# A change to a kernel

A Trainium2 kernel in raw Bass. Each change is traced through the code before it is run; then its result is given, and at the end why.

## The inputs

From the reference program:

~~~python
kernel_name = 'mk_xattn_seq_d4_seqx_r8_01e98c'
~~~

The reference program's inputs, by name, type and shape:

~~~text
x: float32 [16, 128, 256]
ctx_1024: float32 [16, 128, 128]
pos_1xS: int32 [1, 128]
mask_BxS_ik0: int32 [16, 128]
mask_BxS2_bk0: bool [16, 128]
L0_xattn_W_mem: float32 [256, 128]
L0_xattn_W_gate: float32 [256, 512]
L0_xattn_b_gate: float32 [256]
L0_xattn_norm_w: float32 [256]
L1_xattn_ln_in_w: float32 [256]
L1_xattn_ln_post_attn_w: float32 [256]
L1_xattn_ln_post_cross_w: float32 [256]
L1_xattn_v_qkv: float32 [256, 768]
L1_xattn_l_qkv: float32 [256, 768]
L1_xattn_v_dense: float32 [256, 256]
L1_xattn_l_dense: float32 [256, 256]
L1_xattn_cq_w: float32 [256, 128]
L1_xattn_ckv_w: float32 [128, 256]
L1_xattn_cdense_w: float32 [128, 256]
L1_xattn_v_gate: float32 [256, 688]
L1_xattn_v_up: float32 [256, 688]
L1_xattn_v_down: float32 [688, 256]
L1_xattn_l_gate: float32 [256, 688]
L1_xattn_l_up: float32 [256, 688]
L1_xattn_l_down: float32 [688, 256]
L2_xattn_ln_q_g: float32 [256]
L2_xattn_ln_q_b: float32 [256]
L2_xattn_Wq: float32 [256, 1024]
L2_xattn_Wkv: float32 [128, 2048]
L2_xattn_Wo: float32 [1024, 256]
L2_xattn_attn_gate: float32 [1]
L2_xattn_ln_ff_g: float32 [256]
L2_xattn_ln_ff_b: float32 [256]
L2_xattn_W1: float32 [256, 1024]
L2_xattn_W2: float32 [1024, 256]
L2_xattn_ff_gate: float32 [1]
L3_xattn_ln_q_g: float32 [256]
L3_xattn_ln_q_b: float32 [256]
L3_xattn_Wq: float32 [256, 1024]
L3_xattn_Wkv: float32 [128, 2048]
L3_xattn_Wo: float32 [1024, 256]
L3_xattn_attn_gate: float32 [1]
L3_xattn_ln_ff_g: float32 [256]
L3_xattn_ln_ff_b: float32 [256]
L3_xattn_W1: float32 [256, 1024]
L3_xattn_W2: float32 [1024, 256]
L3_xattn_ff_gate: float32 [1]
~~~

## The kernel

This version passes the check below. Parts that the changes do not touch are left out, as marked.

~~~python
from contextlib import ExitStack
import numpy as np
import concourse.bass as bass
from concourse import mybir
F32 = mybir.dt.float32
F32R = mybir.dt.float32r
BF16 = mybir.dt.bfloat16
I32 = mybir.dt.int32
U8 = mybir.dt.uint8
ALU = mybir.AluOpType
ACT = mybir.ActivationFunctionType
AX_X = mybir.AxisListType.X
P = 128
B = 16
D = 256
DC = D // P
ROWS = 2
UNITS = 2
ITERS = B // (ROWS * UNITS)
TOK = ROWS * P
BANKS = 8
BANK = 512
HEADS = 16
QUAD = 4
GROUPS = HEADS // QUAD
HD1 = D // HEADS
HDC = P // HEADS
HD2 = 64
INNER = HEADS * HD2
IC = INNER // P
# ... lines 31 to 34 left out
TAIL = P // 2
PRODUCTS = 3
# ... lines 37 to 42 left out
P_RING = 4
PT_RING = 2
SKEW_T = 2
SKEW_O = 3
def layout(parts):
    table, at = {}, 0
# ... lines 49 to 60 left out
THIRD = W1B_COLS // 3
# ... lines 62 to 66 left out
PIECE = 512
VEC = {n: DC * i for i, n in enumerate(
    ["self_w", "cross_w", "mlp_w", "q_g2", "q_b2", "ff_g2", "ff_b2", "q_g3", "q_b3", "ff_g3", "ff_b3"])}
A_, B_ = range(UNITS)
def here(*steps):
    return [(s, 0) for s in steps]
def ahead(*steps):
    return [(s, 1) for s in steps]
def attention(streams):
    groups = [(kind, u, b, g) for kind, u in streams for b in range(ROWS) for g in range(GROUPS)]
# ... lines 77 to 90 stand in the diff
    filled = [list(slot) for slot in slots]
    for steps, first, last in sides:
        n = last - first + 1
        for i, s in enumerate(steps):
            if s[0]:
                filled[first + i * n // len(steps)].append(s)
    return [s for slot in filled for s in slot]
# ... lines 98 to 105 left out
def pre_attn2(u):
    keys_and_values = [s for j in range(IC // 2) for s in (("k2", u, j), ("v2", u, j // 2, j % 2))]
    return [("nT2", u), ("mrow", u)] + keys_and_values + [("q2", u, j) for j in range(IC // 2)]
# ... lines 109 to 118 left out
def steps_self(norms, pre):
# ... lines 120 to 123 left out
        for slot, steps in ((0, [("ck", u), ("cv", u), ("mask", u, 0), keys[0]]), (1, [keys[1], ("maskedT", u, 0)]),
                            (2, [("mask", u, 1)]), (3, [keys[2], ("maskedT", u, 1)]),
                            (4, [("dense", u), ("norm_cross", u)]), (5, [("scale_cross", u), keys[3]]),
                            (6, [("nT", u)]), (7, [("cq", u)])):
            sides.append((here(*steps), (u + 1) * n + slot, (u + 1) * n + slot))
    end = 4 * n + SKEW_O - 1
# ... lines 130 to 142 left out
def steps_mlp1(norms, pre):
    def hidden(u):
        steps = []
# ... lines 146 to 150 left out
    return weave([here(s) for s in hidden(A_) + hidden(B_) + [("down", A_), ("down", B_)]],
                 (here(*pre_mlp1(B_)), 3, 4),
                 (ahead(*norms[0:2]), h, h + 4),
                 (ahead(*norms[2:3]), 2 * h, 2 * h),
                 (here(("end", A_), ("end", B_)), 2 * h, 2 * h + 1),
                 (ahead(*pre[:2]), 2 * h, 2 * h),
# ... lines 157 to 180 stand in the diff
        return [("w1", u, j) for j in range(F2C // 2)]
    h = F2C // 2
    return weave([here(s) for s in hidden(A_) + hidden(B_) + [("w2", A_), ("w2", B_)]],
                 (here(*pre_ff2(B_)), 0, 0),
                 (ahead(*norms), 1, 2 * h - 2),
# ... lines 186 to 190 left out
EVENTS = {
# ... lines 192 to 194 left out
    "norm_self": "stats aggr square mean eps pow rstd", "norm_mlp": "stats aggr square mean eps pow rstd",
    "norm_cross": "stats aggr square mean eps rstd", "norm_q": "stats aggr eps rstd",
    "norm_ff": "stats aggr eps rstd", **{f"scale_{norm}": "xn" for norm in ("self", "cross", "mlp", "q", "ff")}, "spread": "done",
    "xvT": "mm copied", "xlT": "mm copied", "qk": "mm halves sum", "v1": "mm copied", "qT": "mm copied",
    "kT": "mm flat", "scores": "mm max exp", "turn": "mm copied", "values": "mm rinv normed",
# ... lines 200 to 206 stand in the diff
EVENTS = {kind: events.split() for kind, events in EVENTS.items()}
EMPTIED = {k: e[-1] for k, e in EVENTS.items() if e} | {"qk": "halves", "nT2": "wide", "w1": "gelu", "up1": "product"}
LAST = {"cdense", "down", "wo", "w2"}
class Phase:
    def __init__(self, index, before):
        self.index = index
        self.layer, self.weave, norm, pre = PLAN[index]
        self.norms = [(f"{kind}_{norm}", u) for u in range(UNITS) for kind in ("norm", "scale")] if norm else []
        self.pre = pre(A_)
# ... lines 216 to 219 left out
        self.of_kind, self.place = {}, {}
# ... lines 221 to 223 left out
        if index in (3, 5):
# ... lines 225 to 229 left out
        self.base = dict(before)
        self.after = {k: before.get(k, 0) + ITERS * self.of_kind.get(k, 0) for k in {*before, *self.of_kind}}
        kinds = ("round", "split", "finish")
        for kind in kinds:
            for i, piece in enumerate(self.once):
# ... lines 235 to 242 stand in the diff
        self.bank = {s: i % BANKS for i, s in enumerate(jobs)}
    def count(self, step, event, it):
        kind = step[0]
        before = PRIME.get((kind, event), 0) + self.base.get(kind, 0)
        return it * self.of_kind[kind] + (before + self.place[step] + 1)
    def earlier(self, step, n):
        same = sorted((s for s in self.place if s[0] == step[0]), key=self.place.get)
        at = self.place[step] - n
        return same[at % len(same)], -(at // len(same))
PHASES = []
for _i in range(len(PLAN)):
    PHASES.append(Phase(_i, PHASES[-1].after if PHASES else {}))
def between(ph):
# ... lines 256 to 260 left out
    steps = [(ph, 0, s) if early else (old, ITERS - 1, s) for s, early in old.weave(ph.norms, ph.pre)]
    once = [(ph, 0, s) for s in ph.once]
    if ph.index == 2:
        of_a, of_b = (steps.index((old, ITERS - 1, ("scores", "cross", u, ROWS - 1, GROUPS - 1))) for u in range(UNITS))
        thirds = [[s for s in once if s[2][2] // 6 == n] for n in range(3)]
        return (steps[:of_a + 1] + spread(steps[of_a + 1:of_b + 1], thirds[0])
                + spread(steps[of_b + 1:], thirds[1]) + thirds[2])
    if ph.index in (3, 5):
        if ph.index == 3:
# ... lines 270 to 276 stand in the diff
    return spread(steps, once)
def spread(steps, more):
    out, done = [], 0
    for i, s in enumerate(steps):
        n = len(more) * (i + 1) // len(steps)
        out += [s] + more[done:n]
        done = n
    return out
PRIME = {(k, EMPTIED[k]): max(ph.of_kind.get(k, 0) for ph in PHASES) for k in EMPTIED}
# ... lines 286 to 289 left out
def build(nc, dram, out):
    with ExitStack() as ctx:
        def sb(name, shape, dt=F32):
            return ctx.enter_context(nc.sbuf_tensor(name, shape, dt))
# ... lines 294 to 299 left out
        sems = {}
        for kind, events in EVENTS.items():
            for e in events:
                sems[kind, e] = ctx.enter_context(nc.semaphore(f"{kind}_{e}"))
# ... lines 304 to 322 left out
        ctxT = [sb(f"ctxT{u}", [P, TOK]) for u in range(UNITS)]
        xn = [sb_twin(f"xn{u}", [P, ROWS, EXPERTS, D]) for u in range(UNITS)]
        xT = [sb_twin(f"xT{u}", [P, EXPERTS, DC, TOK]) for u in range(UNITS)]
        hT = [sb_twin(f"hT{u}", [P, 12 * TOK]) for u in range(UNITS)]
        kbd = [sb_twin(f"kbd{u}", [P, IC * ROWS * 2 * P]) for u in range(UNITS)]
# ... lines 328 to 333 stand in the diff
        rsum0 = sb("rsum0", [P, UNITS, ROWS])
        rinv0 = sb("rinv0", [P, UNITS, ROWS])
        stats = sb("stats", [P, UNITS, ROWS, 6])
        aggr = sb("aggr", [P, UNITS, ROWS, 2])
        ms = sb("ms", [P, UNITS, 4, ROWS])
# ... lines 339 to 354 left out
        media = p_ring[2][:, :].bitcast(U8)
# ... lines 356 to 360 left out
        ps = [ctx.enter_context(nc.psum_tensor(f"bank{k}", [P, BANK], F32)) for k in range(BANKS)]
        mrow = [kbd[u][:, IC * TOK:IC * TOK + TOK // 2].bitcast(BF16).rearrange("p (b t) -> p b t", b=ROWS)
# ... lines 363 to 374 left out
        def piece(s):
            name, i = s[1:]
            part = slice(i * PIECE, (i + 1) * PIECE)
            if name == "experts":
                third, at = divmod(i, 6)
                end = min((at + 1) * PIECE, THIRD)
                if third < 2:
                    low = kbd[third][:, at * PIECE:end]
                else:
                    low = v[at // 3][:, at % 3 * PIECE:at % 3 * PIECE + end - at * PIECE]
# ... lines 385 to 398 left out
        def down_weights(n):
            at = n * D
            low = v[0][:, at:at + D] if at < PRODUCTS * PIECE else v[1][:, at - PRODUCTS * PIECE:at - PRODUCTS * PIECE + D]
# ... lines 402 to 415 left out
            at = 0 if e == 2 else f % 2 * TOK
            return [h[:, at:at + TOK] for h in pair]
        def x_low(u, c):
            return xn[u][:, c, 1, :]
# ... lines 420 to 430 stand in the diff
        for u in range(UNITS):
            w = View()
            h = hT[u]
            w.qT1 = h[:, 0:512].rearrange("p (b c t) -> p b c t", b=ROWS, c=DC)
# ... lines 435 to 449 left out
            w.xT0 = h[:, 0:512].rearrange("p (c t) -> p c t", c=DC)
            w.memT = h[:, 512:1024].rearrange("p (c t) -> p c t", c=DC)
            w.mixT = h[:, 1024:1536].rearrange("p (b c t) -> p b c t", b=ROWS, c=DC)
            w.mem = kbd[u][:, 0:512].rearrange("p (b d) -> p b d", b=ROWS)
# ... lines 454 to 462 stand in the diff
            return bass.ds(it * (UNITS * ROWS) + u * ROWS, ROWS)
        def row(it, u, b):
            return bass.ds(it * (UNITS * ROWS) + (u * ROWS + b), 1)
        def after(ph, it, step, event, back=0):
            return sems[step[0], event], ph.count(step, event, it - back)
        def split(ph, name, i):
            return sems["finish", "hi"], PRIME["finish", "hi"] + ph.base.get("finish", 0) + ph.place["finish", name, i] + 1
# ... lines 470 to 473 left out
        def run(eng, stages, ready=None):
# ... lines 475 to 494 left out
        def _(sp):
# ... lines 496 to 507 left out
            for dst, src in ((consts, "consts"), (pos_i, "pos"), (tt, "tt"), (media, "media")):
                part = dram[src].broadcast_to([P, B * P]) if src == "media" else dram[src]
# ... lines 510 to 519 left out
            for ph in PHASES:
# ... lines 521 to 529 left out
                if ph.index == 1:
# ... lines 531 to 534 left out
                    for e in range(EXPERTS):
                        for i, name in enumerate(("gate", "up")):
                            given = dram["w1b"][:, (2 * e + i) * GIVEN1B:(2 * e + i + 1) * GIVEN1B]\
                                .rearrange("p (c n) -> p c n", c=DC)
                            side = (0 if i != e else 1) * TAIL
# ... lines 540 to 576 left out
        def _(pe):
            def mm(dst, lhsT, rhs, first, last):
                return pe.matmul(dst, lhsT, rhs, start=first, stop=last)
# ... lines 580 to 583 left out
            def turn(s, dst_of, blocks):
                bank = ps[dst_of]
                for i, src in enumerate(blocks):
                    t = pe.transpose(bank[:, i * P:(i + 1) * P], src, ident[:])
                t.then_inc(sems[s[0], "mm"], 1)
# ... lines 589 to 594 left out
                t.then_inc(sems[s[0], "mm"], 1)
# ... lines 596 to 600 left out
                t.then_inc(sems[s[0], "mm"], 1)
# ... lines 602 to 610 left out
                t.then_inc(sems[s[0], "mm"], 1)
# ... lines 612 to 620 left out
                t.then_inc(sems[s[0], "mm"], 1)
# ... lines 622 to 633 left out
                t.then_inc(sems[s[0], "mm"], 1)
# ... lines 635 to 638 left out
            def qk(ph, it, s, bank):
# ... lines 640 to 646 left out
                t.then_inc(sems[s[0], "mm"], 1)
            def v1(ph, it, s, bank):
# ... lines 649 to 654 left out
                t.then_inc(sems[s[0], "mm"], 1)
            def qkT(ph, it, s, bank):
                u, at = s[1], 0 if s[0] == "qT" else D
                pe.wait_ge(*after(ph, it, ("qk", u, ROWS - 1), "sum"))
                turn(s, ph.bank[s], [qk_of(u, b)[:, at + c * P:at + (c + 1) * P] for b in range(ROWS) for c in range(DC)])
            def scores(ph, it, s, bank):
# ... lines 661 to 663 left out
                if kind == "self":
                    pe.wait_ge(*after(ph, it, ("qT", u), "copied"))
                    pe.wait_ge(*after(ph, it, ("spread", kind, u, b, g // 2), "done"))
                    mm(bank[:, :], ident16[:, :], causal16[:, :].unsqueeze(1).broadcast_to([P, QUAD, P]), True, False)
                    t = mm(bank[:, :], w.qT1[:, b, g // 2, :], w.k1[:, b, heads, :], False, True)
                elif kind == "cross":
                    pe.wait_ge(*after(ph, it, ("cq", u), "copied"))
                    pe.wait_ge(*after(ph, it, ("spread", kind, u, b, g // 2), "done"))
                    t = mm(bank[:, :], w.cqT[:, b * P:(b + 1) * P], w.k1[:, b, heads, :], True, True)
                t.then_inc(sems[s[0], "mm"], 1)
            def scores_of_pairs(ph, it, s):
# ... lines 675 to 677 left out
                pe.wait_ge(*after(ph, it, ("q2", u, g + 1), "copied"))
                pe.wait_ge(*after(ph, it, ("k2", u, g + 1), "copied"))
                pe.wait_ge(*after(ph, it, ("mrow", u), "done"))
# ... lines 681 to 683 left out
                at = slice(b * P, (b + 1) * P)
                for j in range(QUAD):
                    m = g // 2 * QUAD + j
                    for bank, part in halves:
                        t = mm(bank[:, j * P:(j + 1) * P], w.qT2[part, m, at], w.k2[part, m, at], False, j == QUAD - 1)
# ... lines 689 to 708 stand in the diff
                pe.wait_ge(*after(ph, it, ("mask", u, b), "done"))
                turn(s, ph.bank[s], [xn[u][:, b, e, c * P:(c + 1) * P] for e in range(EXPERTS) for c in range(DC)])
            def dense(ph, it, s, bank):
                u = s[1]
                for b in range(ROWS):
                    pe.wait_ge(*after(ph, it, ("maskedT", u, b), "copied"))
# ... lines 715 to 718 left out
                t.then_inc(sems[s[0], "mm"], 1)
            def nT(ph, it, s, bank):
                u = s[1]
                pe.wait_ge(*after(ph, it, ({1: "scale_cross", 3: "scale_q", 5: "scale_q", 4: "scale_ff", 6: "scale_ff"}[ph.index], u), "xn"))
                turn(s, ph.bank[s], [xn[u][:, b, 0, c * P:(c + 1) * P] for c in range(DC) for b in range(ROWS)])
            def cq(ph, it, s, bank):
                u = s[1]
                pe.wait_ge(*after(ph, it, ("nT", u), "copied"))
                for c in range(DC):
                    t = mm(bank[:, 0:TOK], weight(w_att, W1A, "cq")[:, c, :], xT[u][:, 0, c, :], c == 0, c == DC - 1)
                t.then_inc(sems[s[0], "mm"], 1)
# ... lines 730 to 735 left out
            def cv(ph, it, s, bank):
# ... lines 737 to 740 left out
                t.then_inc(sems[s[0], "mm"], 1)
# ... lines 742 to 751 left out
                t.then_inc(sems[s[0], "mm"], 1)
            def hidden1(ph, it, s, bank):
# ... lines 754 to 760 left out
                for k in range(2):
# ... lines 762 to 766 left out
                    w, low = weight(w_ff, W1B, f"{of}{x}"), expert_low(of, x)
                    part = slice(n * P, (n + 1) * P)
# ... lines 769 to 771 left out
                t.then_inc(sems[s[0], "mm"], 1)
            def down(ph, it, s, bank):
# ... lines 774 to 776 left out
                for b in range(ROWS):
                    part = slice(b * P, (b + 1) * P)
# ... lines 779 to 781 left out
                t.then_inc(sems[s[0], "mm"], 1)
            def q2(ph, it, s, bank):
                u, j = s[1:]
                pe.wait_ge(*after(ph, it, ("nT2", u), "lo"))
                if j == 0:
                    pe.wait_ge(*split(ph, "q", 3))
                for k in range(2):
                    part = slice((2 * j + k) * P, (2 * j + k + 1) * P)
# ... lines 790 to 793 left out
                t.then_inc(sems[s[0], "mm"], 1)
# ... lines 795 to 802 left out
                t.then_inc(sems[s[0], "mm"], 1)
            def v2(ph, it, s, bank):
                u, b, j = s[1:]
                at = INNER + j * BANK
                mm(bank[:, :], ctxT[u][:, b * P:(b + 1) * P], weight(w_att, W2A, "kv")[:, 0, at:at + BANK],
# ... lines 808 to 815 stand in the diff
                pe.wait_ge(*split(ph, "o", 3))
                for b in range(ROWS):
                    for m in range(IC):
                        low = b * INNER + m * P
# ... lines 820 to 822 left out
                t.then_inc(sems[s[0], "mm"], 1)
            def w1(ph, it, s, bank):
                u, j = s[1:]
                pe.wait_ge(*after(ph, it, ("nT2", u), "lo"))
                if j == 0:
                    pe.wait_ge(*split(ph, "w", 3))
                for k in range(2):
                    part = slice((2 * j + k) * P, (2 * j + k + 1) * P)
# ... lines 831 to 834 left out
                t.then_inc(sems[s[0], "mm"], 1)
            def w2(ph, it, s, bank):
                u = s[1]
                pe.wait_ge(*after(ph, it, ("w1", u, F2C // 2 - 1), "lo"))
                pe.wait_ge(*split(ph, "w", 7))
                for b in range(ROWS):
                    for f in range(F2C):
                        part = slice(b * P, (b + 1) * P)
# ... lines 843 to 845 left out
                t.then_inc(sems[s[0], "mm"], 1)
            stages = dict(memT=memT, mem=mem, score0=score0, turn0=turn0, mix0=mix0, mixT=mixT, gate0=gate0,
                          xvT=expertT, xlT=expertT, xvT2=expertT,
                          xlT2=expertT, qk=qk, v1=v1, qT=qkT, kT=qkT, scores=scores, turn=turn_p,
                          values=values, maskedT=maskedT, dense=dense, nT=nT, nT2=nT, cq=cq, ck=ck, cv=cv, coT=coT,
                          cdense=cdense, gate1=hidden1, up1=hidden1, down=down, q2=q2, k2=k2, v2=v2, oT2=oT2,
                          wo=wo, w1=w1, w2=w2)
# ... lines 853 to 906 left out
        def _(dve):
            def copy(ph, it, s, dst, src):
                dve.wait_ge(*after(ph, it, s, "mm"))
                dve.tensor_copy(dst, src).then_inc(sems[s[0], "copied"], 1)
# ... lines 911 to 920 left out
                dve.reciprocal(rinv0[:, u, :], rsum0[:, u, :]).then_inc(sems[s[0], "rinv"], 1)
# ... lines 922 to 924 left out
                                       rinv0[:, u, :].unsqueeze(2).broadcast_to([P, ROWS, D]), ALU.mult).then_inc(sems[s[0], "normed"], 1)
# ... lines 926 to 929 left out
            def spread(ph, it, s, of):
# ... lines 931 to 940 left out
            def out0(ph, it, s, bank):
# ... lines 942 to 957 left out
            def scale(ph, it, s, bank):
                which, u = s[0][len("scale_"):], s[1]
                dve.wait_ge(*after(ph, it, ("norm_" + which, u), "rstd"))
                if which == "mlp":
                    dve.wait_ge(*after(ph, it, ("up1", u, 1, PRODUCTS), "mm", back=1))
                elif which == "cross":
                    dve.wait_ge(*after(ph, it, ("maskedT", u, ROWS - 1), "mm"))
                else:
                    dve.wait_ge(*after(ph, it, ("nT" if which == "self" else "nT2", u), "mm", back=1))
                if ph.index == 3 and isinstance(it, int) and it == 0:
                    dve.wait_ge(*after(PHASES[2], ITERS - 1, ("up1", u, 1, PRODUCTS), "mm"))
# ... lines 969 to 979 left out
            def qk(ph, it, s, bank):
# ... lines 981 to 989 left out
                dve.tensor_tensor(by_sin[:, :, 0:half], heads[:, :, half:HD1],
                                  rope[:, 1:2, 0:half].broadcast_to([P, n, half]), ALU.mult)
                dve.tensor_tensor(by_sin[:, :, half:HD1], heads[:, :, 0:half],
                                       rope[:, 1:2, half:HD1].broadcast_to([P, n, half]), ALU.mult).then_inc(sems[s[0], "halves"], 1)
            def scores(ph, it, s, bank):
# ... lines 995 to 1001 stand in the diff
                i = ph.place[s]
                w = head_width(kind) + 1
                r = bank[:, 0:QUAD * w].rearrange("p (h w) -> p h w", w=w)
                dve.wait_ge(*after(ph, it, s, "mm"))
                dve.reciprocal(rinv[:, i % 2, :], r[:, :, w - 1]).then_inc(sems[s[0], "rinv"], 1)
                dve.wait_ge(*after(ph, it, s, "rinv"))
                dve.tensor_tensor(out_of(kind, u, b, g), r[:, :, 0:w - 1],
                                       rinv[:, i % 2, :].unsqueeze(2).broadcast_to([P, QUAD, w - 1]), ALU.mult).then_inc(sems[s[0], "normed"], 1)
# ... lines 1010 to 1014 left out
            def up1(ph, it, s, bank):
# ... lines 1016 to 1018 left out
                high, low = h_pair1(u, e, j)
# ... lines 1020 to 1022 left out
                if j < PRODUCTS:
                    factor = bank[:, :] if j < 2 else bank[:, TOK:2 * TOK]
                    dve.tensor_tensor(product, factor, product, ALU.mult).then_inc(sems[s[0], "product"], 1)
                else:
                    for x in range(EXPERTS):
                        part = slice(x * TAIL, (x + 1) * TAIL)
# ... lines 1029 to 1031 left out
                dve.tensor_copy(rounded(high), product).then_inc(sems[s[0], "hi"], 1)
                dve.wait_ge(*after(ph, it, s, "hi"))
                dve.tensor_tensor(rounded(low), product, rounded(high), ALU.subtract).then_inc(sems[s[0], "h"], 1)
# ... lines 1035 to 1043 left out
                t.then_inc(sems[s[0], "lo"], 1)
# ... lines 1045 to 1050 left out
                   .then_inc(sems[s[0], "copied"], 1)
            def split_piece(ph, it, s, bank):
                high, low = piece(s)
                dve.wait_ge(*after(ph, it, ("round",) + s[1:], "done"))
                dve.tensor_tensor(rounded(low), high, rounded(low), ALU.subtract).then_inc(sems[s[0], "lo"], 1)
            def nT2(ph, it, s, bank):
                u = s[1]
                dve.wait_ge(*after(ph, it, s, "hi"))
                low = xn[u][:, :, 1, :]
                dve.tensor_tensor(rounded(low), low, rounded(xT[u][:, 0, :, :]), ALU.subtract).then_inc(sems[s[0], "lo"], 1)
            def oT2_low(ph, it, s, bank):
# ... lines 1062 to 1064 left out
                low = o[u][:, b * INNER + j * BANK:b * INNER + (j + 1) * BANK].rearrange("p (m t) -> p m t", m=4)
                dve.wait_ge(*after(ph, it, s, "hi"))
                dve.tensor_tensor(rounded(low), bank[:, :].rearrange("p (m t) -> p m t", m=4),
                                       rounded(views[u].oT2[:, 4 * j:4 * j + 4, b * P:(b + 1) * P]), ALU.subtract).then_inc(sems[s[0], "lo"], 1)
            def w1(ph, it, s, bank):
                u, j = s[1:]
                high, low = (h[:, 2 * j:2 * j + 2, :] for h in (views[u].h2, views[u].h2_low))
                dve.wait_ge(*after(ph, it, s, "gelu"))
                dve.tensor_copy(rounded(high), low).then_inc(sems[s[0], "hi"], 1)
                dve.wait_ge(*after(ph, it, s, "hi"))
                dve.tensor_tensor(rounded(low), low, rounded(high), ALU.subtract).then_inc(sems[s[0], "lo"], 1)
            def end(ph, it, s, bank):
                u = s[1]
                x_u = x_all[:, rows(it, u), :]
                if ph.index == 0:
                    dve.wait_ge(*after(ph, it, ("out0", u), "rstd"))
# ... lines 1081 to 1084 left out
                    return t.then_inc(sems[s[0], "done"], 1)
# ... lines 1086 to 1089 left out
                    t = dve.tensor_tensor(x_u, r, x_u, ALU.add)
                else:
                    n = {("wo", 2): 0, ("w2", 2): 1, ("wo", 3): 2, ("w2", 3): 3}[job[0], ph.layer]
                    t = dve.scalar_tensor_tensor(out=x_u, in0=r, scalar=tgates[:, n:n + 1], in1=x_u,
                                                 op0=ALU.mult, op1=ALU.add)
# ... lines 1095 to 1101 stand in the diff
            dve.tensor_copy(pos_f[:, 0, :], pos_i[:, :]).then_inc(setup_v, 1)
            dve.wait_ge(setup_v, 1)
            dve.tensor_scalar(pos_f[:, 1, :], pos_f[:, 0, :], 0.0, float(P), ALU.is_lt, ALU.mult).then_inc(setup_v, 1)
            dve.wait_ge(setup_v, 2)
            dve.tensor_tensor(pos_f[:, 0, :], pos_f[:, 0, :], pos_f[:, 1, :], ALU.add).then_inc(setup_v, 1)
# ... lines 1107 to 1113 left out
            dve.tensor_tensor(vm[:, :, 0], vm[:, :, 0], vm[:, :, 1], ALU.mult).then_inc(setup_v, 1)
            dve.wait_ge(setup_v, 8)
            dve.tensor_scalar(vm[:, :, 1], vm[:, :, 0], -1.0, 1.0, ALU.mult, ALU.add).then_inc(setup_v, 1)
            dve.tensor_scalar(media16[:, :, :], media[:, :].rearrange("p (b t) -> p b t", b=B), 0.0, MASKED,
                              ALU.is_equal, ALU.mult).then_inc(setup_v, 1)
            dve.memset(share16[:, :], 1.0 / HD2).then_inc(setup_v, 1)
# ... lines 1120 to 1134 left out
        def _(act):
            def copy(ph, it, s, dst, src, scale=1.0, event="copied", func=ACT.Copy):
                act.wait_ge(*after(ph, it, s, "mm"))
                act.activation(dst, src, func, scale=scale).then_inc(sems[s[0], event], 1)
            def memT(ph, it, s, bank):
                copy(ph, it, s, views[s[1]].memT, bank[:, :].rearrange("p (c t) -> p c t", c=DC), D ** -0.5)
            def score0(ph, it, s, bank):
                u = s[1]
                act.wait_ge(*after(ph, it, s, "max"))
                for b in range(ROWS):
                    t = act.activation(p_ring[u][:, b * P:(b + 1) * P], bank[:, b * P:(b + 1) * P], ACT.Exp,
                                       bias=nmax[:, u, b:b + 1], accum_out=rsum0[:, u, b:b + 1])
                t.then_inc(sems[s[0], "exp"], 1)
# ... lines 1148 to 1151 left out
            def out0(ph, it, s, bank):
                w = views[s[1]]
                act.wait_ge(*after(ph, it, ("gate0", s[1]), "biased"))
                act.activation(w.z, w.z, ACT.Tanh, scale=0.5).then_inc(sems[s[0], "tanh"], 1)
            def expertT(ph, it, s, bank):
# ... lines 1157 to 1159 left out
                for c in range(DC):
                    to = xT[u][:, e, c, :]
                    t = act.activation(to if ph.index == 1 else rounded(to), bank[:, c * TOK:(c + 1) * TOK], ACT.Copy,
                                       scale=vec[:, at + c:at + c + 1])
                t.then_inc(sems[s[0], "copied" if ph.index == 1 else "hi"], 1)
            def v1(ph, it, s, bank):
                copy(ph, it, s, v_view("self", s[1])[:, :, :, 0:HD1],
                     bank[:, :].rearrange("p (b h d) -> p b h d", b=ROWS, h=HEADS))
            def qT(ph, it, s, bank):
                copy(ph, it, s, views[s[1]].qT1, bank[:, :].rearrange("p (b c t) -> p b c t", b=ROWS, c=DC), HD1 ** -0.5)
            def scores(ph, it, s, bank):
                i = ph.place[s]
# ... lines 1172 to 1181 stand in the diff
                copy(ph, it, s, views[s[1]].k_flat, bank[:, :], event="flat")
            def ck(ph, it, s, bank):
                act.wait_ge(*after(ph, it, spreads("cross", s[1])[-1], "done", back=1))
                copy(ph, it, s, views[s[1]].ck_flat, bank[:, 0:TOK], event="flat")
            def maskedT(ph, it, s, bank):
# ... lines 1187 to 1189 left out
            def nT(ph, it, s, bank):
                u = s[1]
                act.wait_ge(*after(ph, it, s, "mm"))
                for c in range(DC):
                    at = VEC["cross_w"] + c
                    t = act.activation(xT[u][:, 0, c, :], bank[:, c * TOK:(c + 1) * TOK], ACT.Copy,
                                       scale=vec[:, at:at + 1])
                t.then_inc(sems[s[0], "copied"], 1)
            def nT2(ph, it, s, bank):
# ... lines 1199 to 1201 left out
                for c in range(DC):
                    g, a = (VEC[f"{name}_{x}{ph.layer}"] + c for x in "gb")
                    t = act.activation(x_low(u, c), bank[:, c * TOK:(c + 1) * TOK], ACT.Identity,
                                       scale=vec[:, g:g + 1], bias=vec[:, a:a + 1])
                t.then_inc(sems[s[0], "wide"], 1)
                act.wait_ge(*after(ph, it, s, "wide"))
                act.activation(rounded(xT[u][:, 0, :, :]), xn[u][:, :, 1, :], ACT.Copy).then_inc(sems[s[0], "hi"], 1)
            def cq(ph, it, s, bank):
                copy(ph, it, s, views[s[1]].cqT, bank[:, 0:TOK], HDC ** -0.5)
            def cv(ph, it, s, bank):
# ... lines 1212 to 1215 left out
            def gate1(ph, it, s, bank):
                before, back = ph.earlier(("up1",) + s[1:], 2)
                act.wait_ge(*after(ph, it, before, "h", back))
                copy(ph, it, s, silu[ph.place[("up1",) + s[1:]] % 2], bank[:, :], event="silu", func=ACT.Silu)
            def half1(ph, it, s, bank):
                job = ("up1",) + s[1:]
                to, bank = silu[ph.place[job] % 2], ps[ph.bank[job]]
                before, back = ph.earlier(job, 2)
                act.wait_ge(*after(ph, it, before, "h", back))
# ... lines 1225 to 1232 left out
            def q2(ph, it, s, bank):
                u, j = s[1:]
                copy(ph, it, s, views[u].qT2[:, 2 * j:2 * j + 2, :], bank[:, :].rearrange("p (m t) -> p m t", m=2),
                     HD2 ** -0.5)
# ... lines 1237 to 1244 stand in the diff
                copy(ph, it, s, rounded(views[u].oT2[:, 4 * j:4 * j + 4, b * P:(b + 1) * P]),
                     bank[:, :].rearrange("p (m t) -> p m t", m=4), event="hi")
            def w1(ph, it, s, bank):
                u, j = s[1:]
                copy(ph, it, s, views[u].h2_low[:, 2 * j:2 * j + 2, :], bank[:, :].rearrange("p (f t) -> p f t", f=2),
                     event="gelu", func=ACT.Gelu)
            def round_piece(ph, it, s, bank):
                high, low = piece(s)
# ... lines 1253 to 1256 left out
                if ph.index == 2:
                    third, at = divmod(s[2], 6)
                    last = ("scores", "cross", third) if third < 2 else ("values", "cross", at // 3)
                    act.wait_ge(*after(PHASES[1], ITERS - 1, last + (ROWS - 1, GROUPS - 1), "mm"))
                if ph.index == 3:
                    act.wait_ge(*after(PHASES[2], ITERS - 1, ("down", s[2] // 2 if s[1] == "q" else B_), "mm"))
                act.activation(rounded(low), high, ACT.Copy).then_inc(sems[s[0], "done"], 1)
            def finish(ph, it, s, bank):
                high, _ = piece(s)
                act.wait_ge(*after(ph, it, ("split",) + s[1:], "lo"))
                act.activation(rounded(high), high, ACT.Copy).then_inc(sems[s[0], "hi"], 1)
            stages = dict(round=round_piece, finish=finish, memT=memT, score0=score0, turn0=turn0, mixT=mixT, out0=out0, xvT=expertT, xlT=expertT, xvT2=expertT, xlT2=expertT,
                          v1=v1, qT=qT, kT=kT, ck=ck, scores=scores, maskedT=maskedT, nT=nT, nT2=nT2, cq=cq, cv=cv, coT=coT, gate1=gate1, half1=half1,
# ... lines 1270 to 1278 left out
        def _(pool):
            def to_rstd(ph, it, s, bank):
# ... lines 1281 to 1297 left out
                if experts:
                    pool.wait_ge(*after(ph, it, s, "pow"))
                    pool.tensor_tensor(rstd[:, u, :, :], ms[:, u, 3, :].unsqueeze(2).broadcast_to([P, ROWS, EXPERTS]),
                                            vm_here[:, u, :, :], ALU.mult).then_inc(sems[s[0], "rstd"], 1)
            def qk(ph, it, s, bank):
# ... lines 1303 to 1305 left out
            def mask(ph, it, s, bank):
                u, b = s[1:]
                pool.wait_ge(*after(ph, it, ("values", "self", u, b, GROUPS - 1), "normed"))
                pool.tensor_tensor(xn[u][:, b, :, :],
                                        o[u][:, 1024 + b * D:1024 + (b + 1) * D].unsqueeze(1).broadcast_to([P, EXPERTS, D]),
                                        vm_here[:, u, b, :].unsqueeze(2).broadcast_to([P, EXPERTS, D]), ALU.mult).then_inc(sems[s[0], "done"], 1)
            def spread_keys(ph, it, s, bank):
                kind, u, b, half = s[1:]
                w = views[u]
                pool.wait_ge(*after(ph, it, ({"self": "kT", "cross": "ck"}[kind], u), "flat"))
                if (b, half) == (0, 0):
                    other, back = ("cross", 1) if kind == "self" else ("self", 0)
                    pool.wait_ge(*after(ph, it, ("scores", other, u, ROWS - 1, GROUPS - 1), "exp", back))
                n = HEADS // 2
                if kind == "self":
                    src, rows_of = w.k_flat[:, (2 * b + half) * P:(2 * b + half + 1) * P], head_rows[:, 0:n]
                else:
# ... lines 1323 to 1332 stand in the diff
                pool.wait_ge(*after(ph, it, ("scores", "media", u, ROWS - 1, GROUPS - 1), "mm", back=1))
# ... lines 1334 to 1340 stand in the diff
                    pool.sem_inc(sems[kind, event], n)
            pool.sem_inc(primed, 1)
            pool.wait_ge(setup_v, VECTOR_SETUP)
            def ready(ph):
# ... lines 1345 to 1358 left out
def kernel(**inputs):
# ... lines 1360 to 1398 left out
    part = np.arange(P)[:, None]
# ... lines 1400 to 1404 left out
    for name, array in arrays.items():
        array = np.ascontiguousarray(array)
        given[f"in_{name}"] = array
        dram[name] = nc.dram_tensor(f"in_{name}", array.shape, mybir.dt.from_np(array.dtype), kind="ExternalInput").ap()
# ... lines 1409 to 1412 left out
~~~

## The check

Each version is built for the chip and then run in the instruction-level simulator with its race detector on. The run must end, and the outputs must be finite and agree with the reference within bounds. A version can fail by a data race, a semaphore race, a deadlock, NaN or inf, wrong values, a read of memory that it has not written, or a refusal by the build. The simulator fills memory that was never written with NaN and refuses most reads of bytes that still belong to an earlier tile.

## Change 1, to the kernel above

~~~diff
--- before.py
+++ after.py
@@ -77,14 +77,29 @@
     slots = []
     for i in range(len(groups) + SKEW_O):
         slot = []
-        if i < len(groups) and groups[i][0] != "media":
+        if i < len(groups):
             slot += here(("scores",) + groups[i])
-        elif i < len(groups) and i % 2 == 0:
-            slot += here(("scores",) + groups[i], ("scores",) + groups[i + 1])
         if 0 <= i - SKEW_T < len(groups):
             slot += here(("turn",) + groups[i - SKEW_T])
         if 0 <= i - SKEW_O < len(groups):
             slot += here(("values",) + groups[i - SKEW_O])
+        slots.append(slot)
+    return slots
+def pairs_of_heads(streams):
+    pairs = [("media", u, b, 2 * i) for u in streams for b in range(ROWS) for i in range(GROUPS // 2)]
+    slots = []
+    for k in range(len(pairs) + 2):
+        slot = []
+        if 0 <= k - 2 < len(pairs):
+            slot += here(*[("turn",) + pairs[k - 2][:3] + (pairs[k - 2][3] + i,) for i in range(2)])
+        if 0 <= k - 1 < len(pairs):
+            slot += here(("share",) + pairs[k - 1])
+        if 0 <= k - 3 < len(pairs):
+            slot += here(("oT2_low",) + pairs[k - 3][1:3] + (pairs[k - 3][3] // 2,))
+        if k < len(pairs):
+            slot += here(*[("scores",) + pairs[k][:3] + (pairs[k][3] + i,) for i in range(2)])
+        if 0 <= k - 2 < len(pairs):
+            slot += here(("oT2",) + pairs[k - 2][1:3] + (pairs[k - 2][3] // 2,))
         slots.append(slot)
     return slots
 def weave(slots, *sides):
@@ -157,24 +172,17 @@
                  (ahead(*pre[2:]), 2 * h, 2 * h + 1),
                  (ahead(*norms[3:]), 2 * h + 1, 2 * h + 1))
 def steps_attn2(norms, pre):
-    def low(u):
-        return here(*[("oT2_low", u, b, j) for b in range(ROWS) for j in range(2)])
-    n = ROWS * GROUPS
-    end = 2 * n + SKEW_O - 1
-    a, b = (here(*[("oT2", u, b, j) for b in range(ROWS) for j in range(2)]) for u in range(UNITS))
-    return weave(attention([("media", A_), ("media", B_)]),
-                 (here(*pre_attn2(B_)), 0, n - 2),
-                 (a, n, n + SKEW_O),
-                 (low(A_), n + 1, n + SKEW_O + 1),
-                 (here(("wo", A_), ("end", A_)), n + SKEW_O + 2, n + SKEW_O + 2),
-                 (ahead(*norms), n, n + 3),
-                 (b[0:3], end - 3, end - 1),
-                 (low(B_)[0:2], end - 2, end - 1),
-                 (ahead(*pre[:-3]), n + SKEW_O + 1, end - 1),
-                 (ahead(*pre[-3:-2]), end, end),
-                 (b[3:], end, end),
-                 (ahead(*pre[-2:]), end, end),
-                 (low(B_)[2:], end, end),
+    n = ROWS * GROUPS // 2
+    end = 2 * n + 1
+    return weave(pairs_of_heads([A_, B_]),
+                 (here(*pre_attn2(B_)), 0, n - 1),
+                 (ahead(*norms[0:2]), n, n),
+                 (ahead(*norms[2:]), n + 1, n + 1),
+                 (ahead(*pre[0:2]), n + 2, n + 2),
+                 (here(("wo", A_), ("end", A_)), n + 3, n + 3),
+                 (ahead(*pre[2:10]), n + 2, end - 1),
+                 (ahead(*pre[10:]), end, end),
+                 (here(("oT2_low", B_, ROWS - 1, 1)), end, end),
                  (here(("wo", B_), ("end", B_)), end, end))
 def steps_ff2(norms, pre):
     def hidden(u):
@@ -200,7 +208,7 @@
     "mask": "done", "maskedT": "mm copied", "dense": "mm added", "nT": "mm copied",
     "nT2": "mm wide hi lo", "round": "done", "split": "lo", "finish": "hi", "cq": "mm copied", "ck": "mm flat",
     "cv": "mm copied", "coT": "mm copied", "cdense": "mm", "gate1": "mm silu", "half1": "silu", "up1": "mm product hi h",
-    "xvT2": "mm hi lo", "xlT2": "mm hi lo", "zero": "done", "mrow": "done",
+    "xvT2": "mm hi lo", "xlT2": "mm hi lo", "mrow": "done", "share": "rinv done",
     "down": "mm", "q2": "mm copied", "k2": "mm copied", "v2": "mm copied", "oT2": "mm hi lo", "oT2_low": "",
     "wo": "mm", "w1": "mm gelu hi lo", "w2": "mm", "end": "done",
 }
@@ -235,8 +243,6 @@
                 self.place[(kind,) + piece] = i
             self.of_kind[kind] = 0
             self.after[kind] = before.get(kind, 0) + len(self.once)
-        self.place[("zero",)] = 0
-        self.of_kind["zero"] = 0
         self.once = [(kind,) + self.once[i - late] for i in range(len(self.once) + 2)
                      for late, kind in enumerate(kinds) if 0 <= i - late < len(self.once)]
         jobs = [s for s, _ in body if "mm" in EVENTS[s[0]]]
@@ -270,7 +276,7 @@
             last = [(old, ITERS - 1, (kind, B_)) for kind in ("down", "end")]
             steps = [s for s in steps if s not in last]
             at = steps.index((ph, 0, ("v2", A_, 0, 0)))
-            steps[at:at] = last + [(ph, 0, ("zero",))]
+            steps[at:at] = last
         at = steps.index((ph, 0, ("q2", A_, 0)))
         q, o = ([s for s in once if s[2][1] == name] for name in "qo")
         return (steps[:at] + q if ph.index == 3 else spread(steps[:at], q)) + spread(steps[at:], o)
@@ -328,6 +334,8 @@
         v = [sb_twin(f"v{u}", [P, ROWS * HEADS * (HD2 + 1)]) for u in range(UNITS)]
         o = [sb_twin(f"o{u}", [P, ROWS * INNER]) for u in range(UNITS)]
         p_ring = [sb_twin(f"p{i}", [P, BANK]) for i in range(P_RING)]
+        rsum = sb("rsum", [P, P_RING, QUAD])
+        rshare = sb("rshare", [P, P_RING, QUAD])
         pT_ring = [sb_twin(f"pT{i}", [P, BANK]) for i in range(PT_RING)]
         nmax = sb("nmax", [P, P_RING, QUAD])
         rinv = sb("rinv", [P, 2, QUAD])
@@ -420,11 +428,9 @@
         def head_width(kind):
             return {"self": HD1, "cross": HDC, "media": HD2}[kind]
         def v_view(kind, u):
-            w = head_width(kind) + 1
+            w = head_width(kind) + (kind != "media")
             at = ROWS * HEADS * (HD1 + 1) if kind == "cross" else 0
             return v[u][:, at:at + ROWS * HEADS * w].rearrange("p (b h w) -> p b h w", b=ROWS, h=HEADS)
-        def head_of(kind, g, j):
-            return g // 2 * 2 * QUAD + 2 * j + g % 2 if kind == "media" else g * QUAD + j
         class View:
             pass
         views = []
@@ -454,9 +460,6 @@
             views.append(w)
         def out_of(kind, u, b, g):
             w = head_width(kind)
-            if kind == "media":
-                pairs = o[u][:, b * INNER + g // 2 * BANK:b * INNER + (g // 2 + 1) * BANK]
-                return pairs.rearrange("p (m s w) -> p m s w", m=QUAD, s=2)[:, :, g % 2, :]
             at = {"self": b * D, "cross": 512 + b * P}[kind] + 1024
             return o[u][:, at + g * QUAD * w:at + (g + 1) * QUAD * w].rearrange("p (h w) -> p h w", w=w)
         def rows(it, u):
@@ -689,20 +692,20 @@
                         if j == QUAD - 1:
                             t.then_inc(sems["scores", "mm"], 1)
             def turn_p(ph, it, s, bank):
-                pe.wait_ge(*after(ph, it, ("scores",) + s[1:], "exp"))
+                if s[1] == "media":
+                    pe.wait_ge(*after(ph, it, ("share",) + s[1:4] + (s[4] // 2 * 2,), "done"))
+                else:
+                    pe.wait_ge(*after(ph, it, ("scores",) + s[1:], "exp"))
                 turn(s, ph.bank[s], [p_ring[ph.place[s] % P_RING][:, j * P:(j + 1) * P] for j in range(QUAD)])
             def values(ph, it, s, bank):
                 kind, u, b, g = s[1:]
                 pe.wait_ge(*after(ph, it, ("turn",) + s[1:], "copied"))
-                if (b, g) == (0, 0) and kind == "media":
-                    if ph.index == 3:
-                        pe.wait_ge(sems["zero", "done"], 1)
                 if (b, g) == (0, 0):
-                    pe.wait_ge(*after(ph, it, {"self": ("v1", u), "cross": ("cv", u), "media": ("v2", u, ROWS - 1, 1)}[kind], "copied"))
+                    pe.wait_ge(*after(ph, it, {"self": ("v1", u), "cross": ("cv", u)}[kind], "copied"))
                 w = head_width(kind) + 1
                 for j in range(QUAD):
                     t = mm(bank[:, j * w:(j + 1) * w], pT_ring[ph.place[s] % PT_RING][:, j * P:(j + 1) * P],
-                           v_view(kind, u)[:, b, head_of(kind, g, j), :], True, True)
+                           v_view(kind, u)[:, b, g * QUAD + j, :], True, True)
                 t.then_inc(sems[s[0], "mm"], 1)
             def maskedT(ph, it, s, bank):
                 u, b = s[1:]
@@ -808,8 +811,13 @@
                         True, True).then_inc(sems[s[0], "mm"], 1)
             def oT2(ph, it, s, bank):
                 u, b, j = s[1:]
-                pe.wait_ge(*after(ph, it, ("values", "media", u, b, 2 * j + 1), "normed"))
-                turn(s, ph.bank[s], [o[u][:, b * INNER + m * P:b * INNER + (m + 1) * P] for m in range(4 * j, 4 * j + 4)])
+                pe.wait_ge(*after(ph, it, ("turn", "media", u, b, 2 * j + 1), "copied"))
+                pe.wait_ge(*after(ph, it, ("v2", u, b, j), "copied"))
+                for i in range(QUAD):
+                    for side in range(2):
+                        to = bank[side * HD2:(side + 1) * HD2, i * P:(i + 1) * P]
+                        t = mm(to, v_view("media", u)[:, b, j * 8 + 2 * i + side, :], pT_ring[side][:, i * P:(i + 1) * P], True, True)
+                t.then_inc(sems[s[0], "mm"], 1)
             def wo(ph, it, s, bank):
                 u = s[1]
                 pe.wait_ge(*after(ph, it, ("oT2", u, ROWS - 1, 1), "lo"))
@@ -995,7 +1003,16 @@
                 dve.wait_ge(*after(ph, it, s, "mm"))
                 dve.tensor_reduce(nmax[:, ph.place[s] % P_RING, :], bank[:, :].rearrange("p (h t) -> p h t", h=QUAD),
                                        AX_X, ALU.max, negate=True).then_inc(sems[s[0], "max"], 1)
+            def share(ph, it, s, bank):
+                u, b, g = s[2:]
+                i = ph.place[("scores",) + s[1:]] % P_RING
+                dve.wait_ge(*after(ph, it, ("scores", "media", u, b, g + 1), "exp"))
+                dve.reciprocal(rshare[:, i:i + 2, :], rsum[:, i:i + 2, :]).then_inc(sems[s[0], "rinv"], 1)
             def turn(ph, it, s, bank):
+                if s[1] == "media":
+                    u, b, g = s[2:]
+                    before, back = ph.earlier(("oT2", u, b, g // 2), 1)
+                    dve.wait_ge(*after(ph, it, before, "mm", back))
                 copy(ph, it, s, pT_ring[ph.place[s] % PT_RING][:, :], bank[:, :])
             def values(ph, it, s, bank):
                 kind, u, b, g = s[1:]
@@ -1095,7 +1112,7 @@
                 t.then_inc(sems[s[0], "done"], 1)
             stages = dict(mem=mem, score0=score0, mix0=mix0, gate0=gate0, out0=out0, norm_self=norm, norm_cross=norm,
                           norm_mlp=norm, norm_q=norm, norm_ff=norm, scale_self=scale, scale_cross=scale,
-                          scale_mlp=scale, scale_q=scale, scale_ff=scale, qk=qk, scores=scores, turn=turn,
+                          scale_mlp=scale, scale_q=scale, scale_ff=scale, qk=qk, scores=scores, turn=turn, share=share,
                           values=values, dense=dense, up1=up1, k2=k2, end=end, split=split_piece, nT2=nT2,
                           oT2_low=oT2_low, w1=w1, xvT2=expertT2, xlT2=expertT2)
             dve.wait_ge(consts_in, 16 * 4)
@@ -1172,10 +1189,14 @@
                 act.wait_ge(*after(ph, it, s, "max"))
                 before, back = ph.earlier(("turn",) + s[1:], P_RING)
                 act.wait_ge(*after(ph, it, before, "copied", back))
+                i %= P_RING
                 for j in range(QUAD):
                     part = slice(j * P, (j + 1) * P)
-                    t = act.activation(p_ring[i % P_RING][:, part], bank[:, part], ACT.Exp,
-                                       bias=nmax[:, i % P_RING, j:j + 1])
+                    if s[1] == "media":
+                        t = act.activation(p_ring[i][:, part], bank[:, part], ACT.Exp, bias=nmax[:, i, j:j + 1],
+                                           accum_out=rsum[:, i, j:j + 1])
+                    else:
+                        t = act.activation(p_ring[i][:, part], bank[:, part], ACT.Exp, bias=nmax[:, i, j:j + 1])
                 t.then_inc(sems[s[0], "exp"], 1)
             def kT(ph, it, s, bank):
                 act.wait_ge(*after(ph, it, spreads("self", s[1])[-1], "done", back=1))
@@ -1237,8 +1258,8 @@
             def v2(ph, it, s, bank):
                 u, b, j = s[1:]
                 if ph.index == 3:
-                    act.wait_ge(sems["zero", "done"], 1)
-                copy(ph, it, s, v_view("media", u)[:, b, j * 8:(j + 1) * 8, 0:HD2],
+                    act.wait_ge(*after(PHASES[2], ITERS - 1, ("down", B_), "mm"))
+                copy(ph, it, s, v_view("media", u)[:, b, j * 8:(j + 1) * 8, :],
                      bank[:, :].rearrange("p (h d) -> p h d", d=HD2))
             def oT2(ph, it, s, bank):
                 u, b, j = s[1:]
@@ -1323,10 +1344,12 @@
                     src, rows_of = w.ck_flat[:, b * P:(b + 1) * P], head_rows[:, (half + 1) * n:(half + 2) * n]
                 pool.tensor_tensor(w.k1[:, b, half * n:(half + 1) * n, :], src.unsqueeze(1).broadcast_to([P, n, P]),
                                         rows_of.unsqueeze(2).broadcast_to([P, n, P]), ALU.mult).then_inc(sems[s[0], "done"], 1)
-            def zero(ph, it, s, bank):
-                pool.wait_ge(*after(PHASES[2], ITERS - 1, ("down", B_), "mm"))
-                for u in range(UNITS):
-                    t = pool.memset(v_view("media", u)[:, :, :, HD2], 1.0)
+            def share(ph, it, s, bank):
+                i = ph.place[("scores",) + s[1:]] % P_RING
+                pool.wait_ge(*after(ph, it, s, "rinv"))
+                for at in (i, i + 1):
+                    p = p_ring[at][:, :].rearrange("q (h t) -> q h t", h=QUAD)
+                    t = pool.tensor_tensor(p, p, rshare[:, at, :].unsqueeze(2).broadcast_to([P, QUAD, P]), ALU.mult)
                 t.then_inc(sems[s[0], "done"], 1)
             def media_rows(ph, it, s, bank):
                 u = s[1]
@@ -1334,7 +1357,7 @@
                 if ph.index == 3:
                     pool.wait_ge(*after(PHASES[2], ITERS - 1, ("up1", B_, 1, PRODUCTS), "mm"))
                 pool.tensor_copy(mrow[u][:, :, :], media16[:, rows(it, u), :]).then_inc(sems[s[0], "done"], 1)
-            stages = dict(zero=zero, mrow=media_rows, spread=spread_keys, out0=to_rstd, norm_self=to_rstd, norm_mlp=to_rstd,
+            stages = dict(share=share, mrow=media_rows, spread=spread_keys, out0=to_rstd, norm_self=to_rstd, norm_mlp=to_rstd,
                           norm_cross=to_rstd, norm_q=to_rstd, norm_ff=to_rstd, qk=qk, mask=mask)
             for (kind, event), n in PRIME.items():
                 if n:
~~~

### Trace

1. The diff, in order.
 - `attention` loses its media branch. `pairs_of_heads` makes slots 0..9 from 8 pairs.
 - `steps_attn2` is rewoven.
 - `EVENTS` drops `zero` and gains `share: rinv done`. `Phase` and `between` lose `zero`.
 - New SBUF `rsum` and `rshare`, each [128,4,4] fp32.
 - `v_view("media")` narrows from 65 to 64 columns per head. `head_of` and the media `out_of` go.
 - PE: `turn_p` waits on `share`; `values` serves self/cross only; `oT2` becomes eight matmuls from `v` and `pT_ring`.
 - DVE: new `share`; `turn` waits on an earlier `oT2`.
 - ACT: media exp gains `accum_out`; `v2` waits on `down`.
 - Pool: `zero` is replaced by `share`.

2. Schedule. Pairs 0..3 are unit A, 4..7 unit B. Slot k holds turn(k-2) twice, share(k-1), oT2_low(k-3), scores(k) twice, oT2(k-2). Slot 0 has scores 0 only. Slot 3 has turns of pair 1, share 2, low 0, scores 3, oT2 1. Slot 9 has turns of pair 7, low 6, oT2 7. Low 7 would need slot 10, but `("oT2_low", B_, ROWS - 1, 1)` is added at `end` = 9 before `wo` B. Low 3 is in slot 6 and `wo` A in slot 7. All eight lows precede their `wo`.

3. Head order. Old `head_of` gave g//2*8 + 2j + g%2. The new index is `j * 8 + 2 * i + side`, with `pT_ring[side]`. A media turn's place is even exactly when g is even, so side 0 holds even g. Head and ring agree. Output partitions side*64.. give the layout two 64-wide heads had after the old transpose.

4. Matmul legality. lhsT is [128,64], rhs [128,128], out [64,128] at partition 0 or 64. Each is a single group with start set. The Trainium skill's PSUM page says `first_mm` clears bits, not data, over the bank in the quadrants written, and no later matmul accumulates here, so both halves survive. Eight writes cover columns 0..511 on all partitions; ACT reads nothing unwritten.

5. Could `turn` overwrite `pT_ring` while `oT2` reads it? Pair k's two turns both wait for `ph.earlier(("oT2",...), 1)`, "mm". For pair 0, at = -1 gives place 7, back 1; in phase 3 the count is -8 + 0 + 7 + 1 = 0, which passes. "mm" has no PRIME because EMPTIED of oT2 is "lo". For pair 1 the count is 1. Phase 5 has base 8*ITERS = 32, so its first wait is 32, the last oT2 of phase 3. Before phase 3, the last readers were the `down` matmuls, whose mm the DVE has awaited. The ring is guarded.

6. Deadlock from that wait? PE order is oT2(k-3) in slot k-1, then turn(k-2) in slot k. oT2(k-3) needs the copies of turn(k-3), which the DVE issued in slot k-1. No cycle.

7. `share`. DVE waits for exp of g+1; ACT is strict FIFO, so exp of g is behind it too. i = place % 4 is 0 or 2, so `i:i + 2` stays in the ring. Pool waits for "rinv", multiplies both p tiles, and increments once on the second. PE turns wait for share "done", indexed `s[4] // 2 * 2`, which exists. PRIME adds 8 to share "done", and `count` adds the same 8, so the wait is 9 for the first pair.

8. Reuse of `rsum`, `rshare`, `p_ring`, `nmax` by pair k+2. ACT's exp waits for turn copied four places earlier, that is pair k. Copied follows turn mm, share done, rinv and exp of pair k, so the reads of all four are behind it. DVE's reciprocal for k+2 comes after the turn of pair k+1 in its queue. The max writes to nmax in slot k+2 follow turn(k) copy. Each is ordered through semaphores.

9. Does exp of pair k+2 wait on something later? It needs turn(k), which slot k+2 lists before scores(k+2), on DVE and PE alike. First trips of a phase refer to earlier places. It proceeds.

10. Banks. The media body has 2+8+8+8 (nT2,k2,v2,q2) +16+16+8+2 = 68 jobs against 84 before; both are 4 mod 8, so the wrap is unchanged in kind. The line that waits for an emptied bank is left out. An oT2 bank empties at low, slot k+1, ahead of scores max there. Slots have 5 jobs plus up to four woven; reuse eight jobs on falls after turn and scores of the next slot at the earliest, and that low needs its own `oT2` "hi", those turns and an earlier exp. No cycle appears.

11. `v`. The v2 copy for A of the next iteration is woven from slot 6; the last oT2 A is in slot 5. PE matmuls complete in order, so v2's mm implies oT2's reads are over. For B, v2 in slots 0..3 follows slot 9. PE waits `("v2", u, b, j)` "copied" for each block it reads. No media ones column is read any longer. In phase 3, v2 waits `down` B itself, which `zero` formerly did, and `last` precedes v2 in `between`.

12. Early oT2. Formerly oT2 A began at slot 8, after all scores of A; now at slot 2 with scores 3 to come. Where `w.oT2` lies is left out. If it shares `qT2` or `k2`, oT2(b,j) writes m 4j..4j+3, columns b, exactly the block read by scores pair (b,j), already done. In-place reuse would hold.

13. Early `pre`. pre[2:10] over slots 6..8 puts k2(0), v2, k2(1) in slot 6, before `wo` A in slot 7; before, k2 came after `wo`. This is harmful only if `oT2` shares bytes with `k2`. The view lines are left out. q2 sits in slot 9, after `wo` A, so sharing with `qT2` in `hT` is harmless. mrow A waits for the last A scores mm. The k2 location stays unproven.

14. `pre` of a feed-forward phase may be short: slices [2:10] and [10:] then give empty lists, and `weave` accepts them. Its nT2 A at slot 6 writes `xT` and `xn` low, whose q2 readers for A are finished; norms at slots 4 and 5 wait on nT2 mm.

15. Low precision, space: 128 bytes per partition and one net semaphore more. Pool's operands are all SBUF, as its lack of PSUM access in the Trainium skill's PSUM page requires.

16. Weighing. No fault follows from printed lines. The riskiest access is the `pT_ring` overwrite by `turn`, closed by `dve.wait_ge(*after(ph, it, before, "mm", back))`; the unprinted `oT2`/`k2` placement is the residual risk, and would show as a race or wrong values. The forecast is a pass.

Verdict before the run: it passes the check (chance of passing: 77 in 100).

### Result

The version passed the check.

## Why change 1 passed

A near version deadlocked:

~~~text
DeadlockException: Deadlock detected!
simulate(): machine quiescent with 8 timeline(s) still parked — deadlock:
  Core 0: PE waits for DVE, DVE waits for PE.
  The program has branches, so an instruction said to be still to come may never run.
  Core 0: PE is stuck at I-3419 (EventSemaphore, just before kernel.py:584): oT2_lo (Sem228) is 8 and must be >= 9. DVE I-8488 (TensorTensor, kernel.py:1086) would add 1, but comes 3 instructions after I-8482, where DVE is stuck; 31 more instructions would add to it.
[cut]
~~~

From that version to this one:

~~~diff
--- before.py
+++ after.py
@@ -95,4 +95,6 @@
         if 0 <= k - 1 < len(pairs):
             slot += here(("share",) + pairs[k - 1])
+        if 0 <= k - 3 < len(pairs):
+            slot += here(("oT2_low",) + pairs[k - 3][1:3] + (pairs[k - 3][3] // 2,))
         if k < len(pairs):
             slot += here(*[("scores",) + pairs[k][:3] + (pairs[k][3] + i,) for i in range(2)])
@@ -171,11 +173,8 @@
                  (ahead(*norms[3:]), 2 * h + 1, 2 * h + 1))
 def steps_attn2(norms, pre):
-    def low(u):
-        return here(*[("oT2_low", u, b, j) for b in range(ROWS) for j in range(2)])
     n = ROWS * GROUPS // 2
     end = 2 * n + 1
     return weave(pairs_of_heads([A_, B_]),
                  (here(*pre_attn2(B_)), 0, n - 1),
-                 (low(A_), 3, n + 2),
                  (ahead(*norms[0:2]), n, n),
                  (ahead(*norms[2:]), n + 1, n + 1),
@@ -183,7 +182,6 @@
                  (here(("wo", A_), ("end", A_)), n + 3, n + 3),
                  (ahead(*pre[2:10]), n + 2, end - 1),
-                 (low(B_)[0:3], end - 2, end),
                  (ahead(*pre[10:]), end, end),
-                 (low(B_)[3:], end, end),
+                 (here(("oT2_low", B_, ROWS - 1, 1)), end, end),
                  (here(("wo", B_), ("end", B_)), end, end))
 def steps_ff2(norms, pre):
~~~

The easiest place to break was the reuse of `oT2`'s PSUM bank. `i % BANKS` gives the bank again to the eighth job after it. After pair 0's `oT2` in slot 2 come four woven jobs (`v2`, `k2`, `v2`, `q2`), then two turns and two scores in slot 3. The eighth is slot 3's second `scores`, which must wait for `oT2` "lo".

This version lists `slot += here(("oT2_low",) + pairs[k - 3][1:3] ...` before that slot's scores, so DVE empties the bank before it waits for their "mm".

The near version wove `(low(A_), 3, n + 2)` instead. That kept pair 0's low in slot 3 but, because `weave` appends, after the scores. DVE then sat likely at a scores maximum, waiting for PE, while PE waited for `oT2_lo`. The message shows the value 8, the prime, with 9 required, and the DVE instruction that would add 1 queued behind the one where DVE is stuck. The names and counts come from the message, while the exact DVE wait is inferred from the list order.

The deciding rule comes from the code and message: each engine takes its steps in list order, so the step that frees a bank must precede its own engine's wait for the job that reuses it.

The trace in hindsight. Step 10 decided it, by noting that low stands "ahead of scores max there". Its distance is wrong: "reuse eight jobs on falls after turn and scores of the next slot at the earliest". Four woven jobs, two turns and two scores make the second scores itself the eighth job. The order inside slot 3 is therefore essential, and the step did not see that. Its "5 jobs plus up to four woven" holds for slots 2 to 7 only: slots 0 and 1 have two jobs of their own, slot 8 has three, and slot 9 has three with five woven. The wait for an emptied bank was left out, as the step said.

Step 11, "v2 in slots 0..3": B's fourteen steps put `v2` in slots 0, 1, 2 and 2.

Steps 12, 13 and 14 rested on left-out views or `pre` lists. The pass settles in the simulator that the early `oT2` and early `k2` do no harm there; on the chip that is not run.

To carry over. When rotating PSUM banks are freed by a separately scheduled step, count jobs up to the bank's reuse and check that the freeing step precedes, within the slot too, its engine's wait for the reusing job.
